# A change to a kernel

A Trainium2 kernel in raw Bass. Each change is traced through the code before it is run; then its result is given, and at the end why.

## The inputs

From the reference program:

~~~python
kernel_name = 'mk_conv_preact_d4_conv_nchw16_r4_758e38'
~~~

The reference program's inputs, by name, type and shape:

~~~text
x: float32 [8, 16, 128, 128]
L0_conv_weights: float32 [16, 16, 3, 3]
L0_conv_biases: float32 [16]
L2_conv_weight: float32 [16, 16, 3, 3]
L3_conv_K: float32 [3, 3, 16, 16]
~~~

## The kernel

This version passes the check below. Parts that the changes do not touch are left out, as marked.

~~~python
import concourse.bass as bass
import numpy as np
from concourse import mybir
from contextlib import ExitStack
B, C, H, W = 8, 16, 128, 128
G = 8
GC = C // G
EPS = 1e-5
TAPS = 3
WIN = 8
OUT_ROWS = WIN - TAPS + 1
NBLK = -(-H // OUT_ROWS)
LAST_ROW = H + 1 - WIN
OP = OUT_ROWS * C
FULL = (NBLK - 1) * OUT_ROWS
SPLIT_G = [(0, 4), (4, 4), (8, 4), (12, 4), (16, 4), (20, 2)]
NG = len(SPLIT_G)
WN = TAPS * OP
NMAT = 4
# ... lines 20 to 28 left out
K_EDGE = K_HOT + G
# ... lines 30 to 33 left out
def shape_constants():
    c = np.zeros((128, K_ALL), np.float32)
    q = np.arange(128)
    row, ch = q // C, q % C
# ... lines 38 to 51 left out
    tap = np.zeros((128, TAPS, OUT_ROWS), np.float32)
# ... lines 53 to 62 left out
def at(per, b, n=0):
    return b * per + n
# ... lines 65 to 68 left out
def build(nc, x, w0, b0, w2, w3, consts, y, rows_dram):
# ... lines 70 to 72 left out
    with ctx:
# ... lines 74 to 77 left out
        def sem(name):
            return ctx.enter_context(nc.semaphore(name))
# ... lines 80 to 86 left out
        edge_keep = cst[:, K_EDGE:K_EDGE + 2]
# ... lines 88 to 95 left out
        s_zero = sem("window_edges_zeroed")
        s_toep = sem("stationary_step_done")
        class Conv:
            def __init__(self, name, weights, d=None):
# ... lines 100 to 110 left out
                self.bn = sb(f"bn_{name}", [128, NBLK // 3 + 1, 6])
                self.s_win = sem(f"win_{name}_loaded")
                self.s_stat = sem(f"stat_{name}_ready")
# ... lines 114 to 120 stand in the diff
                self.s_acc = sem(f"acc_{name}_ready")
                self.s_out = sem(f"out_{name}_ready")
                self.s_chain = sem(f"chain_{name}")
        class Lodger:
            def __init__(self, name, own, host):
                self.name, self.base = name, own.base
                self.win, self.d, self.out, self.w, self.scaled = host.win, host.d, host.out, host.w, host.scaled
                self.col = sb(f"col_{name}", [128, 16])
# ... lines 129 to 134 stand in the diff
        cD = Conv("D", w3, cA.d)
        cA1 = Lodger("A1", cA, cC)
        s_pad = sem("pad_C_ready")
        bias = sb("bias", [OP, 1])
        x1 = sb("x1", [H, C, W])
        x2 = sb("x2", [H, C, W])
        DN = sb("DN", [H, C, W])
        st = sb("st", [128, G, 6])
        st_C = sb("st_C", [128, G, 6])
        dev_C = sb("dev_C", [128, 2, G * 2])
        x1_dram = nc.dram_tensor("x1_dram", (H, C, W), f32, kind="Internal").ap()
# ... lines 146 to 151 left out
        V = [sb(f"V{ch}", [128, NMAT, 128]) for ch in range(NCHK)]
        U = [sb(f"U{ch}", [128, NMAT, 128]) for ch in range(NCHK)]
# ... lines 154 to 158 left out
        conv_ps = [pb(f"conv_ps{i}", [128, 4, W]) for i in range(2)]
# ... lines 160 to 169 left out
        sC_bn, sC_sum, sC_ve, sC_sd = (sem(f"rows_C_{n}") for n in ("stat", "sum", "var", "sqrt"))
        s_chainB = sem("chain_B")
        s_chainC = sem("chain_rows_C")
# ... lines 173 to 192 left out
        s_xs = sem("x2_stored")
        s_x2 = sem("x2_ready")
        s_ycol = sem("y_column_ready")
# ... lines 196 to 205 stand in the diff
        n_xs_sp, n_x = windows_of(SP_X), windows_of(POOL_X)
        n_x1d, n_x1 = NG + 1, 2
        n_xs = NCHK + 2
# ... lines 209 to 211 left out
        def load_x(eng, b, g):
            second = isinstance(b, int) and b == 1
            win = (cA1 if second else cA).win
            by_sp, by_pool = (s_xsp1, s_xpool1) if second else (s_xsp, cA.s_win)
            if second:
                eng.wait_ge(s_zero, 2)
            else:
                wait(eng, cA.s_dl, at(NG, b - 1, g + 1))
            k0, kn = SPLIT_G[g]
            for k in range(k0, k0 + kn):
                h0 = window_row(k)
                lo, hi = max(h0, 0), min(h0 + WIN, H)
                eng.dma_start(win[(lo - h0) * C:(hi - h0) * C, k, :],
                              x[bass.ds(b, 1), :, lo:hi, :].rearrange("b c h w -> (b h) c w"))\
                    .then_inc(by_sp if g in SP_X else by_pool, 16)
        def store_x1(sp, b):
            wait(sp, s_x1, at(16 * n_x1, b))
            second = isinstance(b, int) and b == 1
            out = (cA1 if second else cA).out
            for g, (k0, kn) in enumerate(SPLIT_G):
                sp.wait_ge(cA.s_out, at(NG, b, g + 1))
                regular = min(kn, NBLK - 1 - k0)
                rows = x1_dram[OUT_ROWS * k0:OUT_ROWS * (k0 + regular), :, :]
                sp.dma_start(rows.rearrange("(k r) c w -> (r c) k w", r=OUT_ROWS),
                             out[:, k0:k0 + regular, :]).then_inc(s_x1d, 16)
                if regular < kn:
                    first_row = FULL - (LAST_ROW + 1)
                    sp.dma_start(x1_dram[FULL:H, :, :].rearrange("h c w -> (h c) w"),
                                 out[first_row * C:OP, NBLK - 1, :]).then_inc(s_x1d, 16)
        def load_x1(sp, b):
            wait(sp, s_keep, at(1, b))
            wait(sp, s_U, at(NCHK, b - 1, 2))
            sp.wait_ge(s_x1d, at(16 * n_x1d, b, 16 * n_x1d))
            for c0 in (0, C // 2):
                sp.dma_start(x1[:, c0:c0 + C // 2, :], x1_dram[:, c0:c0 + C // 2, :]).then_inc(s_x1, 16)
# ... lines 247 to 256 left out
        def load_x2(sp, b, g):
# ... lines 258 to 262 left out
            k0, kn = SPLIT_G[g]
# ... lines 264 to 284 left out
        n_tail = [3, 3, 5]
        def windows_from_windows_last(sp):
            o, w, last = cC.out, cD.win, NBLK - 1
            wait(sp, cD.s_dl, at(NG, B - 1))
            for (k0, k1, groups), s in zip(TAIL, s_tail):
# ... lines 290 to 294 left out
                sp.dma_start(w[(WIN - 1) * C:, k0:b1, :], o[0:C, k0 + 1:b1 + 1, :]).then_inc(s, 16)
            above = window_row(last) - OUT_ROWS * (last - 1)
            below = OUT_ROWS * last - (LAST_ROW + 1)
            sp.dma_start(w[0:C, last, :], o[above * C:(above + 1) * C, last - 1, :]).then_inc(s_tail[-1], 16)
            sp.dma_start(w[(WIN - 1) * C:, last - 1, :], o[below * C:(below + 1) * C, last, :])\
                .then_inc(s_tail[-1], 16)
        def store_y(sp, b, groups=range(NG), done=None):
            done = done or s_y
            def rows(lo, hi):
                return y[bass.ds(b, 1), :, lo:hi, :].rearrange("b c h w -> (b h) c w")
            wait(sp, s_ycol, at(1, b, 1))
            if 0 in groups:
                sp.dma_start(rows(H - 1, H), cC.out[OP - C:OP, NBLK - 1, :]).then_inc(s_yrow, 16)
            for g in groups:
                k0, kn = SPLIT_G[g]
                wait(sp, cD.s_out, at(NG, b, g + 1))
                for k in reversed(range(k0, k0 + kn)):
                    if k < NBLK - 1:
                        sp.dma_start(rows(OUT_ROWS * k, OUT_ROWS * (k + 1)), cD.out[:, k, :]).then_inc(done, 16)
                    else:
                        first = FULL - (LAST_ROW + 1)
                        sp.dma_start(rows(FULL, H - 1), cD.out[first * C:OP - C, k, :]).then_inc(done, 16)
# ... lines 317 to 320 left out
        class Chain:
            def __init__(self, eng, s, per, b, done=0):
                self.eng, self.s, self.per, self.b, self.n = eng, s, per, b, done
            def __call__(self, ins):
                self.n += 1
                ins.then_inc(self.s, 1)
                self.eng.wait_ge(self.s, at(self.per, self.b, self.n))
# ... lines 328 to 334 stand in the diff
        def shares(dve, link, c, b, main, last):
            rows, j = (OP, 2) if is_tail(c, b) else (128, 0)
            link(dve.tensor_tensor(col(c, PART, rows=rows), last, share[0:rows, j + 1:j + 2], ALU.mult))
            dve.scalar_tensor_tensor(col(c, SUM, rows=rows), main, share[0:rows, j:j + 1],
                                     col(c, PART, rows=rows), ALU.mult, ALU.add).then_inc(c.s_stat, 1)
        def win_stats_1(dve, c, b, *parts):
            n, last = (n_x3 if c is cD else n_x), NBLK // 3
            tail = is_tail(c, b)
            rows, src = (OP, cC.out) if tail else (128, c.win)
            for part in parts:
                turn = b if c is cD or (isinstance(b, int) and b == 0) else b - 1
                if c is cA1 and part < 2:
                    dve.wait_ge(*((s_xsp1, 16 * n_xs_sp), (s_xpool1, 16 * n))[part])
                elif c is cA and part == 0:
                    dve.wait_ge(s_xsp, at(16 * n_xs_sp, turn, 16 * n_xs_sp))
                elif not tail and c is not cA1 and part == (1 if c is cA else 0):
                    dve.wait_ge(c.s_win, at(16 * n, turn, 16 * n))
                for j in (range(3), range(3, 6), range(6, last), ())[part]:
                    if tail:
                        dve.wait_ge(cC.s_out, at(NG, b, (3 * j + 2) // SPLIT_G[0][1] + 1))
                    dve.bn_stats(c.bn[0:rows, j, :], src[:, 3 * j:3 * j + 3, :])
                if part == 2:
                    link = Chain(dve, c.s_chain, NWIN, b)
                    link(dve.bn_stats(c.bn[0:rows, last, :], src[:, NBLK - 1, :]))
                    dve.memset(col(c, SPARE), 0.0)
                    dve.bn_aggr(c.mv[0:rows, 0, :], c.bn[0:rows, 0:last, :])
                    link(dve.bn_aggr(c.mv[0:rows, 1, :], c.bn[0:rows, last, :]))
                if part == 3:
                    link = Chain(dve, c.s_chain, NWIN, b, NWIN_1 - 1)
                    shares(dve, link, c, b, c.mv[0:rows, 0, 0:1], c.mv[0:rows, 1, 0:1])
                    assert link.n == NWIN_1
        def win_stats_2(dve, c, b):
            link = Chain(dve, c.s_chain, NWIN, b, NWIN_1)
            rows = OP if is_tail(c, b) else 128
# ... lines 369 to 371 left out
            link(dve.tensor_scalar(dev2, c.mv[0:rows, :, 0], col(c, MEAN, rows=rows), None, ALU.subtract))
            link(dve.tensor_tensor(dev2, dev2, dev2, ALU.mult))
            link(dve.tensor_tensor(dev2, dev2, c.mv[0:rows, :, 1], ALU.add))
# ... lines 375 to 414 stand in the diff
            k0, kn = SPLIT_G[g]
            dve.wait_ge(c.s_dh, at(NG, b, g + 1))
            dve.scalar_tensor_tensor(c.d[:, 1, k0:k0 + kn, 1:W + 1], c.win[:, k0:k0 + kn, :], col(c, MEAN),
                                     c.d[:, 0, k0:k0 + kn, 1:W + 1].bitcast(f32),
                                     ALU.subtract, ALU.subtract).then_inc(c.s_dl, 1)
        def high_parts(act, c, b, g):
            k0, kn = SPLIT_G[g]
            if c is cD:
                if isinstance(b, int) and b + 2 >= B:
# ... lines 424 to 438 stand in the diff
                if c is cA:
                    wait(act, cD.s_acc, at(NG, b - 2))
            if c is cC and g < 2:
# ... lines 442 to 447 stand in the diff
            rows = OP if is_tail(c, b) else 128
            pe.wait_ge(c.s_stat, at(2, b, 1))
            pe.matmul(win_ps[:, 0:1], same_group[0:rows, :], col(c, SUM, rows=rows), start=True, stop=True)\
                .then_inc(c.s_sum, 1)
        def win_var(pe, c, b):
            rows = OP if is_tail(c, b) else 128
# ... lines 454 to 456 left out
        def row_stats_1(dve, rows, st, s_bn, g0, g1):
            for g in range(g0, g1):
                ins = dve.bn_stats(st[:, g, :], rows[:, GC * g:GC * (g + 1), :])
            if g1 == G:
                ins.then_inc(s_bn, 1)
        def row_stats_2(dve, link, st, dev, s_bn, s_sum, t, b):
            mean = t[:, 0, :]
# ... lines 464 to 472 left out
            dve.tensor_tensor(sq, sq, halves[:, :, 2], ALU.add).then_inc(s_bn, 1)
        def row_sums(st):
            return row_ps[:, 0:4 * G] if st is not st_C else win_ps[:, 320:320 + 4 * G]
        def row_stats_3(dve, link, b):
# ... lines 477 to 479 left out
            dve.tensor_scalar(tB[:, 2, :], tB[:, 4, :], EPS, None, ALU.add).then_inc(sB_ve, 1)
        def row_mean(pe, st, s_bn, s_sum, b):
            pe.wait_ge(s_bn, at(2, b, 1))
            pe.matmul(row_sums(st)[:, 0:2 * G], ones_mean[:, :],
                      st[:, :, :].rearrange("p g (a t) -> p (g a) t", t=3)[:, :, 1],
                      start=True, stop=True).then_inc(s_sum, 1)
        def row_var(pe, st, dev, s_bn, s_sum, b):
            pe.wait_ge(s_bn, at(2, b, 2))
            pe.matmul(row_sums(st)[:, 2 * G:4 * G], ones_var[:, :], dev[:, 1, :], start=True, stop=True)\
                .then_inc(s_sum, 1)
# ... lines 490 to 497 stand in the diff
                pe.wait_ge(s_V0, at(NCHK, b + 1, 2 + g + 1))
# ... lines 499 to 511 stand in the diff
            act.wait_ge(c.s_acc, at(NG, b, g + 1))
            if g == 0:
                if c is cA and not (isinstance(b, int) and b == 0):
                    act.wait_ge(s_x1d, at(16 * n_x1d, b))
                if c is cC and isinstance(b, int) and b == 0:
                    act.wait_ge(s_x1d, 2 * 16 * n_x1d)
                if c is cC:
                    wait(act, cD.s_win, at(16 * n_x3, b))
                    wait(act, s_ycol, at(1, b))
                    wait(act, s_yrow, at(16, b))
                if c is cD:
                    wait(act, s_y, at(16 * n_y, b))
            wn = W - 1 if c is cD else W
            act.activation(c.out[:, k0:k0 + kn, 0:wn], conv_ps[g % 2][0:OP, 0:kn, 0:wn], ACT.Identity,
                           bias=col(c, OUTB, rows=OP)).then_inc(c.s_out, 1)
# ... lines 527 to 534 left out
        def y_column(pool, i):
            pool.wait_ge(cC.s_out, at(NG, i, NG))
            wait(pool, s_y, at(16 * n_y, i))
            copy_column(pool, cD.out[:, :, W - 1:W], cC.out[:, :, W - 1:W]).then_inc(s_ycol, 1)
# ... lines 539 to 548 left out
        def sp_cycle(sp, i, prev, nxt, nxt2):
            if prev:
                windows_from_windows(sp, i - 1)
# ... lines 552 to 560 stand in the diff
            store_x2(sp, i, 3)
            store_x2_edges(sp, i)
# ... lines 563 to 569 stand in the diff
                pe.wait_ge(s_E, at(NCHK, b, ch - 1))
            for m in range(NMAT):
                ins = pe.matmul(R_ps[s][:, m, :], DN[:, NMAT * ch + m, :], DN[:, NMAT * ch + m, :],
                                start=True, stop=True)
            ins.then_inc(s_Gr, 1)
        def pe_norms(pe, b, prev, nxt):
            wait(pe, s_x2, at(NCHK, b))
            for ch in range(NCHK):
# ... lines 578 to 580 left out
                if ch >= 2:
                    if isinstance(b, int) and b < 2:
                        pe.wait_ge(cA.s_out, at(NG, 1, NG + ch - 3))
                    else:
                        pe.wait_ge(cD.s_out, at(NG, b - 2, NG + ch - 3))
# ... lines 586 to 591 stand in the diff
                    conv_group(pe, cC, b - 1, g, None, True)
                if g == 2:
# ... lines 594 to 599 left out
                              start=True, stop=True).then_inc(s_nB, 1)
        def products(pe, out, lhsT, rhs, done):
# ... lines 602 to 610 stand in the diff
                if r > 0:
                    pe.wait_ge(s_x2, at(NCHK, b, ch - 1))
                products(pe, V_ps[s], RX[s], V[ch], s_Vp)
        def pe_power(pe, b, r, k):
            for s in range(2):
                pe.wait_ge(s_R, at(per_R, b, n_R(r, k - 1, s)))
                products(pe, R_ps[s], (RY, RY, RZ)[k - 1][s], (RY, RY2, RZ)[k - 1][s], s_Rp)
        def pe_apply(pe, b, r, j):
            for s in range(2):
# ... lines 620 to 623 left out
                    pe.wait_ge((s_E, s_C3)[j - 2], at(NCHK, b, ch + 1))
                pe.wait_ge(s_V, at(per_V, b, n_V(r, j - 1, s)))
# ... lines 626 to 638 stand in the diff
                if j < 3:
                    pe_gram(pe, i, j + 1)
            for g in range(NG):
                if prev and nxt:
                    conv_group(pe, cA, i + 1, g, (cC, i - 1))
                if prev and nxt and g == 3:
                    win_mean(pe, cD, i - 1)
                if prev and nxt and g == 4:
# ... lines 647 to 681 stand in the diff
                conv_group(pe, cD, i, g, (cC, i))
        def act_sqrt(act, s_ve, s_sd, out, in_, b):
            act.wait_ge(s_ve, at(1, b, 1))
            act.activation(out, in_, ACT.Sqrt).then_inc(s_sd, 1)
        def act_norms(act, b, prev, nxt):
# ... lines 687 to 692 stand in the diff
            for g in range(NG):
                if prev and g < 2:
                    high_parts(act, cC, b - 1, 2 + 2 * g)
# ... lines 696 to 701 left out
        def act_U(act, b, ch):
            act.wait_ge(s_sc, at(1, b, 1))
            for m in range(NMAT):
                ins = act.activation(U[ch][:, m, :], V[ch][:, m, :], ACT.Copy,
                                     scale=scl[:, 3, NMAT * ch + m:NMAT * ch + m + 1])
            ins.then_inc(s_V0s, 1)
        def act_DN(act, b, ch):
# ... lines 709 to 711 left out
            for g in range(ch * NMAT // GC, (ch + 1) * NMAT // GC):
                ins = act.activation(DN[:, GC * g:GC * (g + 1), :], x1[:, GC * g:GC * (g + 1), :], ACT.Identity,
                                     bias=tB[:, 0, g:g + 1], scale=-1.0)
            ins.then_inc(s_DN, 1)
        def win_sqrt(act, c, b):
            act_sqrt(act, c.s_ve, c.s_sd, col(c, SD), col(c, VE), b)
        def keep_x1(act, b):
            wait(act, s_xs, at(16 * n_xs, b))
# ... lines 720 to 725 stand in the diff
                if k == 0:
                    act_U(act, i, 0)
# ... lines 728 to 734 stand in the diff
                    high_parts(act, cA, i + 1, g)
            keep_x1(act, i)
            act_U(act, i, 2)
            act_U(act, i, 3)
            if prev and nxt:
                for g in range(NG):
# ... lines 741 to 743 left out
                    if g == 5:
                        high_parts(act, cD, i - 1, 1)
                        win_sqrt(act, cD, i - 1)
# ... lines 747 to 758 stand in the diff
                    act_DN(act, i + 1, 0)
                    act_DN(act, i + 1, 1)
                if nxt and g == 3:
                    act_DN(act, i + 1, 2)
# ... lines 763 to 771 stand in the diff
            i = B - 1
            for g in range(2, NG):
# ... lines 774 to 779 stand in the diff
            for g in range(NG):
                conv_out(act, cD, i, g)
        NROW_B = 4
        perB = NROW_B + 8
        perRC = 14
        def dve_norms(dve, b, prev, nxt):
# ... lines 786 to 792 left out
            for ch in range(NCHK):
                dve.wait_ge(s_V0, at(NCHK, b, ch + 1))
                ins = dve.tensor_reduce(sums[:, 1, NMAT * ch:NMAT * (ch + 1)], V[ch][:, :, :],
                                        AX.X, ALU.add, apply_absolute_value=True)
            ins.then_inc(s_abs, 1)
# ... lines 798 to 823 left out
        def dve_R0(dve, b, ch):
# ... lines 825 to 828 left out
            for m in range(NMAT):
                ins = dve.scalar_tensor_tensor(RX[s][:, m, :], R_ps[s][:, m, :],
# ... lines 831 to 833 left out
        def dve_step(dve, b, r, j, s):
            ch = 2 * r + s
            dve.wait_ge(s_Vp, at(per_Vp, b, n_Vp(r, j, s)))
            if j == 0:
                dve.wait_ge(s_V0s, at(NCHK, b, ch + 1))
                if ch == 0:
                    dve.wait_ge(s_sc, at(1, b, 1))
                for m in range(NMAT):
                    ins = dve.scalar_tensor_tensor(V[ch][:, m, :], V_ps[s][:, m, :],
                                                   scl[:, 2, NMAT * ch + m:NMAT * ch + m + 1],
                                                   U[ch][:, m, :], ALU.mult, ALU.add)
                ins.then_inc(s_V, 1)
            elif j < APPLIED - 1:
                dve.wait_ge(s_V, at(per_V, b, n_V(r, 0, s)))
                dve.tensor_tensor(VT[s][:, :, :], V_ps[s][:, :, :], V[ch][:, :, :], ALU.add).then_inc(s_V, 1)
            else:
                dve.wait_ge(s_U, at(NCHK, b, ch + 1))
                if ch == 0:
                    wait(dve, s_xs, at(16 * n_xs, b))
                dve.tensor_tensor(x2[:, NMAT * ch:NMAT * (ch + 1), :], V_ps[s][:, :, :],
                                  U[ch][:, :, :], ALU.add).then_inc(s_x2, 1)
        def dve_z_z2(dve, b, r):
            for s in range(2):
                dve.wait_ge(s_R, at(per_R, b, n_R(r, 3, s)))
                dve.tensor_tensor(RX[s][:, :, :], R_ps[s][:, :, :], RZ[s][:, :, :], ALU.add).then_inc(s_E, 1)
        def dve_rows_C_mean(dve, link, b):
# ... lines 860 to 862 left out
            dve.tensor_scalar(col(cC, NEG), col(cC, MEAN), -1.0, None, ALU.mult).then_inc(cC.s_fix, 1)
            link(dve.tensor_copy(col(cC, OUTB), col(cC, MEAN)))
        def dve_rows_C_var(dve, link, b):
            dve.wait_ge(sC_sum, at(2, b, 2))
            link(dve.tensor_reduce(tC[:, 4, :], row_sums(st_C)[:, 2 * G:4 * G].rearrange("p (g a) -> p g a", a=2),
                                   AX.X, ALU.add))
            link(dve.tensor_tensor(pick[:, 1, :], tC[:, 4, :], onehot, ALU.mult))
            link(dve.tensor_reduce(col(cC, T2), pick[:, 1, :], AX.X, ALU.add))
            dve.tensor_scalar(col(cC, VE), col(cC, T2), EPS, None, ALU.add).then_inc(sC_ve, 1)
# ... lines 872 to 878 stand in the diff
            link(dve.reciprocal(tB[:, 5, :], tB[:, 3, :]))
            link(dve.tensor_tensor(tB[:, 1, :], tB[:, 2, :], tB[:, 5, :], ALU.mult))
            link(dve.tensor_tensor(tB[:, 4, :], tB[:, 1, :], tB[:, 3, :], ALU.add))
        def stationary(dve, c, dy):
# ... lines 883 to 885 left out
            dve.tensor_tensor(
# ... lines 887 to 889 left out
                ALU.mult).then_inc(s_toep, 1)
            dve.wait_ge(s_toep, n)
            if dy:
                dve.tensor_tensor(base, base, tmp, ALU.add).then_inc(s_toep, 1)
                dve.wait_ge(s_toep, n + 1)
        def dve_cycle(dve, i, prev, nxt, nxt2):
            middle = prev and nxt
# ... lines 897 to 917 stand in the diff
                low_parts(dve, cA, i + 1, 0)
                dve_step(dve, i, 0, 3, 0)
                dve_step(dve, i, 0, 3, 1)
# ... lines 921 to 931 left out
            else:
                dve_R0(dve, i, 2)
                dve_step(dve, i, 0, 3, 0)
                dve_R0(dve, i, 3)
                dve_step(dve, i, 0, 3, 1)
# ... lines 937 to 950 stand in the diff
                row_stats_1(dve, x2, st_C, sC_bn, 0, G // 2)
            dve_z_z2(dve, i, 1)
            dve_step(dve, i, 1, 1, 0)
            dve_step(dve, i, 1, 1, 1)
            if nxt:
# ... lines 956 to 968 stand in the diff
                link_B = Chain(dve, s_chainB, perB, i + 1)
                row_stats_1(dve, x1, st, sB_bn, G // 2, G)
# ... lines 971 to 982 left out
            if prev:
                low_parts(dve, cD, i - 1, 5)
            if nxt:
# ... lines 986 to 992 stand in the diff
                low_parts(dve, cC, B - 1, g)
# ... lines 994 to 1006 stand in the diff
                k0, kn = SPLIT_G[g]
                pool.wait_ge(cC.s_dl, at(NG, b, g + 1))
                d = cC.d[:, :, k0:k0 + kn, :]
                copy_column(pool, d[:, :, :, 0:1], d[:, :, :, W:W + 1].bitcast(f32))
                copy_column(pool, d[:, :, :, W + 1:W + 2], d[:, :, :, 1:2].bitcast(f32)).then_inc(s_pad, 1)
        def pool_add(pool, b, ch):
# ... lines 1013 to 1016 left out
            pool.tensor_tensor(U[ch][:, :, :], V[ch][:, :, :], kept[:, NMAT * ch:NMAT * (ch + 1), :],
                               ALU.add).then_inc(s_U, 1)
        def pool_powers(pool, b, r):
            def y_y2(s):
                pool.wait_ge(s_R, at(per_R, b, n_R(r, 1, s)))
                pool.tensor_tensor(RC[s][:, :, :], RY[s][:, :, :], RY2[s][:, :, :], ALU.add).then_inc(s_half, 1)
            def y_y2_z(s):
                pool.wait_ge(s_R, at(per_R, b, n_R(r, 2, s)))
                pool.wait_ge(s_half, at(NCHK, b, 2 * r + s + 1))
                pool.tensor_tensor(RC[s][:, :, :], RC[s][:, :, :], RZ[s][:, :, :], ALU.add).then_inc(s_C3, 1)
# ... lines 1027 to 1050 left out
        def load_taps(sp, c):
            sp.dma_start(c.compact[:, :, :, :].rearrange("p y x c -> p (y x c)"),
                         bass.AP(tensor=c.weights.tensor, offset=c.weights.offset,
                                 ap=[[0, WIN], [TAPS * TAPS * C, C], [1, TAPS * TAPS * C]]))\
                .then_inc(s_wld if c is cA else s_wrest, 16)
        @block.sync
        def _(sp):
# ... lines 1058 to 1070 stand in the diff
            for g in SP_X:
# ... lines 1072 to 1077 stand in the diff
        @block.gpsimd
        def _(pool):
            pool.wait_ge(s_zero, 1)
            for g in POOL_X:
                load_x(pool, 0, g)
            pool.memset(ones_mean[:, :], 1.0 / (GC * W)).then_inc(s_init, 1)
            pool.memset(ones_var[:, :], 1.0 / (GC * H * W)).then_inc(s_init, 1)
            pool.memset(ones_all[:, :], 1.0).then_inc(s_init, 1)
            for c in (cA, cA1):
                pool.memset(c.d[:, :, :, 0:1].bitcast(f32), 0.0).then_inc(s_init, 1)
                pool.memset(c.d[:, :, :, W + 1:W + 2].bitcast(f32), 0.0).then_inc(s_init, 1)
# ... lines 1089 to 1093 left out
            pool_pads(pool, B - 1, 2, 3, 4, 5)
            y_column(pool, B - 1)
            store_y(pool, B - 1, POOL_Y, s_y_pool)
# ... lines 1097 to 1102 stand in the diff
            for g in range(NG):
                conv_out(act, cA, 0, g)
                if g == 3:
# ... lines 1106 to 1121 left out
            act_end(act)
        def first_convs(dve):
            win_stats_1(dve, cA, 0, 0, 1, 2, 3)
# ... lines 1125 to 1138 stand in the diff
            for c in (cA, cA1, cD):
                dve.memset(c.win[:, 0, :], 0.0)
                dve.memset(c.win[:, NBLK - 1, :], 0.0).then_inc(s_zero, 1)
# ... lines 1142 to 1196 left out
~~~

## The check

Each version is built for the chip and then run in the instruction-level simulator with its race detector on. The run must end, and the outputs must be finite and agree with the reference within bounds. A version can fail by a data race, a semaphore race, a deadlock, NaN or inf, wrong values, a read of memory that it has not written, or a refusal by the build. The simulator fills memory that was never written with NaN and refuses most reads of bytes that still belong to an earlier tile.

## Change 1, to the kernel above

~~~diff
--- before.py
+++ after.py
@@ -114,7 +114,8 @@
                 self.s_sum = sem(f"sum_{name}_ready")
                 self.s_ve = sem(f"var_{name}_ready")
                 self.s_sd = sem(f"sqrt_{name}_ready")
-                self.s_fix = sem(f"win_{name}_fixed")
+                self.s_fix = sem(f"win_{name}_mean_ready")
+                self.s_edge = sem(f"win_{name}_edge_set")
                 self.s_w = sem(f"w_{name}_ready")
                 self.s_dh = sem(f"dh_{name}_ready")
                 self.s_dl = sem(f"dl_{name}_ready")
@@ -129,6 +130,7 @@
                 self.mv = sb(f"mv_{name}", [128, 2, 2])
                 self.bn = sb(f"bn_{name}", [128, NBLK // 3 + 1, 6])
                 self.s_stat, self.s_sum, self.s_ve, self.s_sd = own.s_stat, own.s_sum, own.s_ve, own.s_sd
+                self.s_edge = own.s_edge
                 self.s_fix, self.s_w, self.s_dh, self.s_dl = own.s_fix, own.s_w, own.s_dh, own.s_dl
                 self.s_acc, self.s_out, self.s_chain = own.s_acc, own.s_out, own.s_chain
         cA, cC = Conv("A", w0), Conv("C", w2)
@@ -196,10 +198,10 @@
         s_y = sem("y_stored")
         s_yrow = sem("y_last_row_stored")
         s_y_pool = sem("y_stored_by_pool")
-        s_first, s_last = sem("first_window_fixed"), sem("last_window_fixed")
         s_tail = [sem(f"last_win_D{p}_loaded") for p in range(3)]
         block = ctx.enter_context(nc.Block())
         SP_X, POOL_X = (0, 1, 2, 5), (3, 4)
+        SP_X01, ACT_X01 = (0, 1), (2, 5)
         SP_Y, POOL_Y = (0, 2, 4, 5), (1, 3)
         def windows_of(groups):
             return sum(SPLIT_G[g][1] for g in groups)
@@ -328,7 +330,7 @@
         MEAN, NEG, VE, SD, T1, T2, INV, OUTB, DEV, ADD, SPARE, PART, SUM = 0, 1, 2, 3, 4, 5, 6, 7, 8, 10, 12, 13, 14
         def col(c, j, n=1, rows=128):
             return c.col[0:rows, j:j + n]
-        NWIN_1, NWIN_2, NWIN_3 = 3, 8, 3
+        NWIN_1, NWIN_2, NWIN_3 = 3, 7, 3
         NWIN = NWIN_1 + NWIN_2 + NWIN_3 + 2
         def is_tail(c, b):
             return c is cD and isinstance(b, int) and b == B - 1
@@ -375,40 +377,31 @@
             shares(dve, link, c, b, col(c, DEV, rows=rows), col(c, DEV + 1, rows=rows))
             link(dve.tensor_scalar(col(c, ADD, 2), edge_drop, col(c, MEAN), None, ALU.mult))
             link(dve.tensor_scalar(col(c, NEG), col(c, MEAN), -1.0, None, ALU.mult))
-            if is_tail(c, b):
-                dve.wait_ge(s_tail[0], 16 * n_tail[0])
-            first = dve.tensor_scalar(c.win[:, 0, :], c.win[:, 0, :], edge_keep[:, 0:1], col(c, ADD),
-                                      ALU.mult, ALU.add)
-            if is_tail(c, b):
-                first.then_inc(s_first, 1)
             if c is not cD:
-                link(dve.tensor_tensor(col(c, OUTB, rows=OP), col(c, MEAN, rows=OP), bias[:, :], ALU.add))
+                dve.tensor_tensor(col(c, OUTB, rows=OP), col(c, MEAN, rows=OP), bias[:, :], ALU.add)\
+                    .then_inc(c.s_fix, 1)
             else:
-                link(dve.tensor_copy(col(c, OUTB), col(c, MEAN)))
-            if is_tail(c, b):
-                dve.wait_ge(s_first, 1)
-                dve.memset(col(c, SPARE), 0.0).then_inc(c.s_fix, 1)
-            else:
-                last_window(dve, c).then_inc(c.s_fix, 1)
+                if is_tail(c, b):
+                    dve.wait_ge(c.s_out, at(NG, b))
+                dve.tensor_copy(col(c, OUTB), col(c, MEAN)).then_inc(c.s_fix, 1)
             assert link.n == NWIN_1 + NWIN_2
-        def last_window(dve, c):
-            return dve.tensor_scalar(c.win[:, NBLK - 1, :], c.win[:, NBLK - 1, :], edge_keep[:, 1:2],
-                                     col(c, ADD + 1), ALU.mult, ALU.add)
         def win_stats_3(dve, c, b):
             link = Chain(dve, c.s_chain, NWIN, b, NWIN_1 + NWIN_2)
             dve.wait_ge(c.s_sum, at(2, b, 2))
             dve.tensor_scalar(col(c, VE), win_ps[:, 1:2], EPS, None, ALU.add).then_inc(c.s_ve, 1)
             dve.wait_ge(c.s_sd, at(1, b, 1))
             half_rsqrt(dve, link, col(c, INV), col(c, VE), col(c, SD), col(c, T1))
-        def win_weights(dve, c, b):
-            conv_weights(dve, Chain(dve, c.s_chain, NWIN, b, NWIN - 2), c, b, col(c, INV))
-        def conv_weights(dve, link, c, b, inv):
+        def win_weights(dve, c, b, split=False):
+            conv_weights(dve, Chain(dve, c.s_chain, NWIN, b, NWIN - 2), c, b, col(c, INV), split)
+        def conv_weights(dve, link, c, b, inv, split):
             if c is not cA1:
                 wait(dve, c.s_acc, at(NG, b))
             if c is cC and isinstance(b, int) and b == 0:
                 dve.wait_ge(cA.s_acc, 2 * NG)
             link(dve.scalar_tensor_tensor(c.scaled[:, :], c.base[:, :], inv, residual, ALU.mult, ALU.add))
             link(dve.tensor_copy(c.w[:, 0, :], c.scaled[:, :]))
+            if split:
+                low_parts(dve, c, b, 0)
             dve.tensor_tensor(c.w[:, 1, :], c.scaled[:, :], c.w[:, 0, :].bitcast(f32), ALU.subtract)\
                 .then_inc(c.s_w, 1)
         def low_parts(dve, c, b, g):
@@ -424,15 +417,17 @@
                     act.wait_ge(cA.s_acc, at(NG, B))
                 else:
                     act.wait_ge(cA.s_acc, at(NG, b + 2, g + 1))
+            if is_tail(c, b) and g == 0:
+                act.wait_ge(s_tail[0], 16 * n_tail[0])
             if is_tail(c, b) and g == 2:
                 act.wait_ge(s_tail[1], 16 * n_tail[1])
             if is_tail(c, b) and g == 4:
                 act.wait_ge(s_tail[2], 16 * n_tail[2])
-            if is_tail(c, b) and g == 5:
-                act.wait_ge(s_last, 1)
+            if is_tail(c, b):
+                act.wait_ge(c.s_acc, at(NG, b - 1, g + 1))
             if g == 0:
                 act.wait_ge(c.s_fix, at(1, b, 1))
-                if c is not cA1:
+                if c is not cA1 and not is_tail(c, b):
                     wait(act, c.s_acc, at(NG, b))
                 if c is cC and isinstance(b, int) and b == 0:
                     act.wait_ge(cA.s_acc, 2 * NG)
@@ -442,6 +437,11 @@
                 act.wait_ge(s_first_C[g], at(16, b, 16))
             if c is cC and g == 2:
                 act.wait_ge(c.s_win, at(16 * n_x2, b, 16 * n_x2))
+            if c is not cC and g in (0, NG - 1):
+                e, k = (0, 0) if g == 0 else (1, NBLK - 1)
+                act.activation(c.win[:, k, :], c.win[:, k, :], ACT.Identity, bias=col(c, ADD + e),
+                               scale=edge_keep[:, e:e + 1]).then_inc(c.s_edge, 1)
+                act.wait_ge(c.s_edge, at(2, b, e + 1))
             act.activation(c.d[:, 0, k0:k0 + kn, 1:W + 1], c.win[:, k0:k0 + kn, :], ACT.Identity,
                            bias=col(c, NEG)).then_inc(c.s_dh, 1)
         def win_mean(pe, c, b):
@@ -490,8 +490,13 @@
         def conv_group(pe, c, b, g, prev, beside=False):
             k0, kn = SPLIT_G[g]
             if g == 0:
-                pe.wait_ge(c.s_w, at(1, b, 1))
-            pe.wait_ge(c.s_dl, at(NG, b, g + 1))
+                if c is cC:
+                    pe.wait_ge(s_chainC, at(perRC, b, perRC))
+                else:
+                    pe.wait_ge(c.s_chain, at(NWIN, b, NWIN))
+                pe.wait_ge(c.s_dh, at(NG, b, 1))
+            else:
+                pe.wait_ge(c.s_dl, at(NG, b, g + 1))
             if c is cC:
                 pe.wait_ge(s_pad, at(NG, b, g + 1))
             if beside and g < 2:
@@ -499,13 +504,25 @@
             elif g >= 2:
                 pe.wait_ge(c.s_out, at(NG, b, g - 1))
             elif prev is not None:
-                pe.wait_ge(prev[0].s_out, at(NG, prev[1], NG - 1 + g))
-            n = 0
-            for dx in range(TAPS):
-                for wp, dp in ((0, 0), (0, 1), (1, 0)):
-                    ins = pe.matmul(conv_ps[g % 2][0:OP, 0:kn, :], c.w[:, wp, dx * OP:(dx + 1) * OP],
-                                    c.d[:, dp, k0:k0 + kn, dx:dx + W], start=n == 0, stop=n == 8)
-                    n += 1
+                pe.wait_ge(prev[0].s_out, at(NG, prev[1], (prev[2] if len(prev) > 2 else NG) - 1 + g))
+            def tap(wp, dp, dx):
+                return pe.matmul(conv_ps[g % 2][0:OP, 0:kn, :], c.w[:, wp, dx * OP:(dx + 1) * OP],
+                                 c.d[:, dp, k0:k0 + kn, dx:dx + W],
+                                 start=(wp, dp, dx) == (0, 0, 0), stop=(wp, dp, dx) == (1, 0, TAPS - 1))
+            if g == 0:
+                for dx in range(TAPS):
+                    tap(0, 0, dx)
+                pe.wait_ge(c.s_dl, at(NG, b, 1))
+                for dx in range(TAPS):
+                    tap(0, 1, dx)
+                pe.wait_ge(c.s_w, at(1, b, 1))
+                for dx in range(TAPS):
+                    ins = tap(1, 0, dx)
+            else:
+                for dx in range(TAPS):
+                    tap(0, 0, dx)
+                    tap(0, 1, dx)
+                    ins = tap(1, 0, dx)
             ins.then_inc(c.s_acc, 1)
         def conv_out(act, c, b, g):
             k0, kn = SPLIT_G[g]
@@ -552,9 +569,12 @@
             if prev and nxt2:
                 for g in SP_X:
                     load_x(sp, i + 2, g)
+            if not prev:
+                store_x1(sp, i + 1)
+                load_x1(sp, i + 1)
             store_x2(sp, i, 0)
             store_x2(sp, i, 1)
-            if nxt:
+            if nxt and prev:
                 store_x1(sp, i + 1)
                 load_x1(sp, i + 1)
             store_x2(sp, i, 2)
@@ -563,7 +583,7 @@
             for g in range(NG):
                 load_x2(sp, i, g)
             if prev:
-                store_y(sp, i - 1)
+                store_y(sp, i - 1, range(NG if nxt else NG - 1))
         def pe_gram(pe, b, ch):
             s = ch % 2
             if ch >= 2:
@@ -586,6 +606,10 @@
                 for m in range(NMAT):
                     ins = pe.transpose(T_ps[ch][:, m, :], DN[:, NMAT * ch + m, :], ident)
                 ins.then_inc(s_T, 1)
+                if isinstance(b, int) and b == 1 and ch == 0:
+                    row_mean(pe, st_C, sC_bn, sC_sum, 0)
+                if isinstance(b, int) and b == 1 and ch == 1:
+                    row_var(pe, st_C, dev_C, sC_bn, sC_sum, 0)
             pe_gram(pe, b, 1)
             for g in range(NG):
                 if prev:
@@ -602,9 +626,11 @@
             for m in range(NMAT):
                 ins = pe.matmul(out[:, m, :], lhsT[:, m, :], rhs[:, m, :], start=True, stop=True)
             ins.then_inc(done, 1)
-        def pe_square(pe, b, r):
+        def pe_square(pe, b, r, mean=None):
             for s in range(2):
                 ch = 2 * r + s
+                if mean and s == 1:
+                    win_mean(pe, *mean)
                 pe.wait_ge(s_R0, at(NCHK, b, ch + 1))
                 products(pe, R_ps[s], RX[s], RX[s], s_Rp)
                 pe.wait_ge(s_V0, at(NCHK, b, ch + 1))
@@ -626,13 +652,11 @@
                 products(pe, V_ps[s], (RZ2, RX, RC)[j - 1][s], V[ch] if j == 1 else VT[s], s_Vp)
         def pe_cycle(pe, i, prev, nxt, nxt2):
             pe_norms(pe, i, prev, nxt)
-            pe_square(pe, i, 0)
-            if prev and nxt:
-                win_mean(pe, cA, i + 1)
+            pe_square(pe, i, 0, (cA, i + 1) if prev and nxt else None)
             pe_power(pe, i, 0, 1)
-            pe_power(pe, i, 0, 2)
             if prev and nxt:
                 win_var(pe, cA, i + 1)
+            pe_power(pe, i, 0, 2)
             pe_power(pe, i, 0, 3)
             for j in range(1, APPLIED):
                 pe_apply(pe, i, 0, j)
@@ -647,35 +671,37 @@
                     win_var(pe, cD, i - 1)
             beside = (cA, i + 1) if nxt else (cC, i - 1)
             pe_square(pe, i, 1)
+            pe_power(pe, i, 1, 1)
             if not nxt:
                 win_mean(pe, cD, i - 1)
-            pe_power(pe, i, 1, 1)
             pe_power(pe, i, 1, 2)
+            pe_power(pe, i, 1, 3)
             if not nxt:
                 win_var(pe, cD, i - 1)
-            pe_power(pe, i, 1, 3)
             pe_apply(pe, i, 1, 1)
             if prev and nxt:
                 conv_group(pe, cD, i - 1, 0, beside)
             pe_apply(pe, i, 1, 2)
             pe_apply(pe, i, 1, 3)
-            for g in range(1 if nxt else 0, NG):
+            for g in range(1 if nxt else 0, NG if nxt else NG - 1):
                 if prev:
                     conv_group(pe, cD, i - 1, g, beside)
                 if nxt and g == 2:
                     row_mean(pe, st, sB_bn, sB_sum, i + 1)
                 if nxt and g == 2 and not prev:
                     row_var(pe, st, dev, sB_bn, sB_sum, i + 1)
-                if g == (3 if nxt else 2):
+                if prev and g == (3 if nxt else 2):
                     row_mean(pe, st_C, sC_bn, sC_sum, i)
                 if nxt and g == 4 and prev:
                     row_var(pe, st, dev, sB_bn, sB_sum, i + 1)
-                if g == (4 if nxt else 3):
+                if prev and g == (4 if nxt else 3):
                     row_var(pe, st_C, dev_C, sC_bn, sC_sum, i)
         def pe_end(pe):
             i = B - 1
             for g in range(NG):
-                conv_group(pe, cC, i, g, (cD, i - 1))
+                conv_group(pe, cC, i, g, (cD, i - 1, NG - 1))
+            pe.wait_ge(cC.s_out, at(NG, i, NG))
+            conv_group(pe, cD, i - 1, NG - 1, None)
             win_mean(pe, cD, i)
             win_var(pe, cD, i)
             for g in range(NG):
@@ -687,6 +713,8 @@
             for ch in range(NCHK):
                 act.wait_ge(s_T, at(NCHK, b, ch + 1))
                 act.activation(V[ch][:, :, :], T_ps[ch][:, :, :], ACT.Copy).then_inc(s_V0, 1)
+                if isinstance(b, int) and b == 1 and ch == 1:
+                    act_sqrt(act, sC_ve, sC_sd, col(cC, SD), col(cC, VE), 0)
             if isinstance(b, int) and b == 1:
                 high_parts(act, cC, 0, 0)
                 high_parts(act, cC, 0, 1)
@@ -720,6 +748,7 @@
             c1 = NMAT * NCHK // 2
             act.activation(x2[:, c1:C, :], x1[:, c1:C, :], ACT.Copy).then_inc(s_keep, 1)
         def act_cycle(act, i, prev, nxt, nxt2):
+            middle = prev and nxt
             act_norms(act, i, prev, nxt)
             for k in range(POWERS):
                 act_step(act, i, 0, k, 0)
@@ -728,7 +757,7 @@
                 act_step(act, i, 0, k, 1)
                 if k == 0:
                     act_U(act, i, 1)
-                if prev and nxt and k == 2:
+                if prev and nxt and k == 1:
                     win_sqrt(act, cA, i + 1)
             if prev and nxt:
                 for g in range(NG):
@@ -747,12 +776,12 @@
             for k in range(POWERS):
                 act_step(act, i, 1, k, 0)
                 act_step(act, i, 1, k, 1)
-                if k == 2 and not nxt:
+                if k == 3 and not nxt:
                     win_sqrt(act, cD, i - 1)
             if prev:
                 for g in range(2 if nxt else 0, NG):
                     high_parts(act, cD, i - 1, g)
-            for g in range(NG):
+            for g in range(NG if nxt else NG - 1):
                 if prev:
                     conv_out(act, cD, i - 1, g)
                 if nxt and g == 2:
@@ -763,9 +792,11 @@
                     act_DN(act, i + 1, 3)
                 if nxt and g == 4:
                     act_sqrt(act, sB_ve, sB_sd, tB[:, 3, :], tB[:, 2, :], i + 1)
-                if g == (4 if nxt else 3):
+                if prev and g == (4 if nxt else 3):
                     act_sqrt(act, sC_ve, sC_sd, col(cC, SD), col(cC, VE), i)
-            if prev:
+                if not nxt and g >= 3:
+                    high_parts(act, cC, i, g - 3)
+            if middle:
                 high_parts(act, cC, i, 0)
                 high_parts(act, cC, i, 1)
         def act_end(act):
@@ -774,6 +805,7 @@
                 high_parts(act, cC, i, g)
             for g in range(NG):
                 conv_out(act, cC, i, g)
+            conv_out(act, cD, i - 1, NG - 1)
             win_sqrt(act, cD, i)
             for g in range(NG):
                 high_parts(act, cD, i, g)
@@ -872,7 +904,7 @@
         def dve_rows_C_weights(dve, link, b):
             dve.wait_ge(sC_sd, at(1, b, 1))
             half_rsqrt(dve, link, col(cC, INV), col(cC, VE), col(cC, SD), col(cC, T1))
-            conv_weights(dve, link, cC, b, col(cC, INV))
+            conv_weights(dve, link, cC, b, col(cC, INV), True)
             assert link.n == perRC, link.n
         def dve_rows_B_end(dve, link, b):
             dve.wait_ge(sB_sd, at(1, b, 1))
@@ -897,21 +929,18 @@
             dve_norms(dve, i, prev, nxt)
             if middle:
                 win_stats_1(dve, cA, i + 1, 2, 3)
+                win_stats_2(dve, cA, i + 1)
             dve_step(dve, i, 0, 0, 0)
-            if middle:
-                win_stats_2(dve, cA, i + 1)
             dve_step(dve, i, 0, 0, 1)
             if middle:
                 win_stats_3(dve, cA, i + 1)
-            if not nxt:
-                win_stats_1(dve, cD, i - 1, 0)
             dve_z_z2(dve, i, 0)
             dve_step(dve, i, 0, 1, 0)
             dve_step(dve, i, 0, 1, 1)
             if middle:
                 win_weights(dve, cA, i + 1)
             if not nxt:
-                win_stats_1(dve, cD, i - 1, 1)
+                win_stats_1(dve, cD, i - 1, 0)
             dve_step(dve, i, 0, 2, 0)
             dve_step(dve, i, 0, 2, 1)
             if middle:
@@ -937,14 +966,11 @@
                 if nxt2:
                     win_stats_1(dve, cA, i + 2, 0)
             if not nxt:
-                win_stats_1(dve, cD, i - 1, 2, 3)
+                win_stats_1(dve, cD, i - 1, 1, 2, 3)
             dve_step(dve, i, 1, 0, 0)
+            dve_step(dve, i, 1, 0, 1)
             if not nxt:
                 win_stats_2(dve, cD, i - 1)
-            dve_step(dve, i, 1, 0, 1)
-            if not nxt:
-                win_stats_3(dve, cD, i - 1)
-                win_weights(dve, cD, i - 1)
             if nxt2:
                 win_stats_1(dve, cA, i + 2, 1)
             if nxt:
@@ -956,13 +982,17 @@
                 dve.wait_ge(s_x1, at(16 * n_x1, i + 1, 16 * n_x1))
                 row_stats_1(dve, x1, st, sB_bn, 0, G // 2)
             else:
-                low_parts(dve, cD, i - 1, 0)
+                win_stats_3(dve, cD, i - 1)
             dve_step(dve, i, 1, 2, 0)
             dve_step(dve, i, 1, 2, 1)
-            if prev:
+            if not nxt:
+                win_weights(dve, cD, i - 1, True)
+            if middle:
                 low_parts(dve, cD, i - 1, 1)
             dve_step(dve, i, 1, 3, 0)
             dve_step(dve, i, 1, 3, 1)
+            if not nxt:
+                low_parts(dve, cD, i - 1, 1)
             if prev:
                 low_parts(dve, cD, i - 1, 2)
             if nxt:
@@ -986,7 +1016,6 @@
                 row_stats_3(dve, link_B, i + 1)
             dve_rows_C_var(dve, link, i)
             dve_rows_C_weights(dve, link, i)
-            low_parts(dve, cC, i, 0)
             low_parts(dve, cC, i, 1)
         def dve_end(dve):
             for g in range(2, NG):
@@ -994,13 +1023,8 @@
             win_stats_1(dve, cD, B - 1, 0, 1, 2, 3)
             win_stats_2(dve, cD, B - 1)
             win_stats_3(dve, cD, B - 1)
-            win_weights(dve, cD, B - 1)
-            for g in range(NG):
-                if g == 4:
-                    dve.wait_ge(s_tail[2], 16 * n_tail[2])
-                    last_window(dve, cD).then_inc(s_last, 1)
-                if g == 5:
-                    dve.wait_ge(s_last, 1)
+            win_weights(dve, cD, B - 1, True)
+            for g in range(1, NG):
                 low_parts(dve, cD, B - 1, g)
         def pool_pads(pool, b, *groups):
             for g in groups:
@@ -1058,13 +1082,13 @@
             sp.dma_start(cst[:, :], consts).then_inc(s_cst, 16)
             load_taps(sp, cA)
             sp.wait_ge(s_zero, 1)
-            for g in SP_X:
+            for g in SP_X01:
                 load_x(sp, 0, g)
             load_taps(sp, cC)
             load_taps(sp, cD)
             sp.dma_start(bias[:, :], bass.AP(tensor=b0.tensor, offset=b0.offset,
                                              ap=[[0, OUT_ROWS], [1, C], [1, 1]])).then_inc(s_wrest, 16)
-            for g in SP_X:
+            for g in SP_X01:
                 load_x(sp, 1, g)
             store_x1(sp, 0)
             load_x1(sp, 0)
@@ -1072,6 +1096,7 @@
                 load_x(sp, 2, g)
             cycles(sp, sp_cycle)
             windows_from_windows_last(sp)
+            store_y(sp, B - 2, (NG - 1,))
             store_y(sp, B - 1, SP_Y)
             sp.wait_ge(s_y, 16 * (n_y * B - windows_of(POOL_Y)))
             sp.wait_ge(s_yrow, 16 * B)
@@ -1097,6 +1122,11 @@
             pool.wait_ge(s_y_pool, 16 * windows_of(POOL_Y))
         @block.scalar
         def _(act):
+            act.wait_ge(s_zero, 1)
+            for g in ACT_X01:
+                load_x(act, 0, g)
+            for g in ACT_X01:
+                load_x(act, 1, g)
             win_sqrt(act, cA, 0)
             for g in range(NG):
                 high_parts(act, cA, 0, g)
@@ -1125,14 +1155,14 @@
             dve.wait_ge(s_wrest, 16 * 3)
             win_stats_2(dve, cA, 0)
             win_stats_3(dve, cA, 0)
-            win_weights(dve, cA, 0)
-            for g in range(NG):
+            win_weights(dve, cA, 0, True)
+            for g in range(1, NG):
                 low_parts(dve, cA, 0, g)
             win_stats_1(dve, cA1, 1, 0, 1, 2, 3)
             win_stats_2(dve, cA1, 1)
             win_stats_3(dve, cA1, 1)
-            win_weights(dve, cA1, 1)
-            for g in range(NG):
+            win_weights(dve, cA1, 1, True)
+            for g in range(1, NG):
                 low_parts(dve, cA1, 1, g)
         @block.vector
         def _(dve):
~~~

### Trace

1. The diff, in order.
- `s_edge` is new per Conv and shared by Lodger; `s_first` and `s_last` go.
- `SP_X01` and `ACT_X01` split the image 0 and 1 loads between SP and ACT.
- `NWIN_2` goes 8 to 7. `win_stats_2` loses both edge fixes, and `s_fix` moves to the OUTB write.
- `conv_weights` gains `split`, with `low_parts(...,0)` between the two halves of `c.w`.
- `high_parts` fixes windows 0 and 21 on ACT and has new tail waits.
- `conv_group` starts group 0 on `s_chain`/`s_chainC` and `s_dh`, then `s_dl`, then `s_w`. `prev` may have a third field.
- `store_x1`/`load_x1` move earlier in SP cycle 0. `store_y` of image 6 leaves out group 5 until later.
- The row statistics of C for image 0 move into `pe_norms(1)`, with the sqrt in `act_norms(1)`.
- Win mean, var and sqrt positions shift in PE, ACT and DVE.
- In the last cycle conv D of image 6 stops at group 4; group 5 moves to `pe_end`/`act_end`.

2. Edge fix on ACT: who orders it? ADD is written through `link`, and OUTB then raises `s_fix`; ACT waits `at(1, b, 1)` at g 0. The activation computes keep*win + ADD, as the removed `tensor_scalar` did. Window 0 raises `s_edge` to 2b+1 and window 21 to 2b+2, each waited before the read by the same engine. cA1 shares the counter at b=1 and gets 3 and 4. DVE's `low_parts` waits `s_dh`, which follows. The `[128,1]` scale and bias are legal on ScalarE, by the Trainium skill's activation page. Closed.

3. Chain counts: one link (OUTB) becomes a plain increment, so 8 to 7 agrees with the assert. NWIN is 3+7+3+2 = 15. `win_weights` starts at 13 and its two links end at 15, the second being the copy into `c.w[:,0,:]`. For C the copy is link `perRC` = 14. So group 0's first three taps have their high weights, the second three have the low data after `s_dl`, and the last three have `c.w[:,1,:]` after `s_w`. Start falls on the first tap and stop on the ninth. Holds.

4. Loads from two queues: SP brings groups 0 and 1, ACT groups 2 and 5, all into `s_xsp` or `s_xsp1`. DVE waits for the whole `16*n_xs_sp`, so no partial count is read as complete. The ACT loads follow `s_zero` 1 for image 0 and 2 for image 1. Image 2's loads wait on `cA.s_dl` of image 1, after those counts were consumed. No fault here.

5. Cycle 0 and image 1: does moving C's row mean and variance make a cycle? PE transposes chunk 0 of image 1, which needs `act_DN(1,0)`; that precedes every C sqrt on ACT. After it comes `row_mean(st_C)`, and after chunk 1 `row_var`. ACT copies V0 for chunks 0 and 1, then takes the sqrt. Chunks 2 and 3 need `cA.s_out` 11 and 12, from the opening convs. Then `high_parts(cC,0,0)` frees DVE's split `low_parts`. The exact DVE order of lines 971 to 982 is left out; the printed lines show no cycle.

6. Tail of D, image 7: `high_parts` waits `c.s_acc` at 36+g+1, so the deferred group 5 is finished before the shared d of that group is overwritten. OUTB waits `c.s_out` 42, so the late `conv_out(cD, 6, 5)` still reads the old bias. `conv_weights` waits `s_acc` 42. SP stores group 5 of image 6 after the tail windows, and `conv_out` of image 7 waits `s_y` for the full count. These close.

7. PSUM banks at the seam between the last cycle and `pe_end`. `conv_ps[g % 2]` gives cD image 6: g 0 bank 0, g 1 bank 1, g 2 bank 0, g 3 bank 1, g 4 bank 0. The run now stops at five groups. Next comes `conv_group(pe, cC, i, g, (cD, i - 1, NG - 1))`: cC g 0 writes `conv_ps[0]` and g 1 writes `conv_ps[1]`. The wait is `at(NG, prev[1], (prev[2] ...) - 1 + g)`:
- g 0: 36 + 5 - 1 + 0 = 40, which means `conv_out` of groups 0 to 3 is done.
- g 1: 41, which means groups 0 to 4 are done.
The last reader of bank 0 is `conv_out(cD, 6, 4)`, whose increment is the 41st. So cC g 0 waits one short. With six groups the same formula gave 5 for bank 0 (group 4) and 6 for bank 1 (group 5), which matched; with an odd count the parities cross.

8. Does another wait of cC g 0 imply the 41st? ACT's order at g 3 is: `conv_out(cD,6,3)`, `act_sqrt` of C, `high_parts(cC,7,0)`; at g 4: `conv_out(cD,6,4)`, then `high_parts(cC,7,1)`.
- `s_chainC` 7*14+14 derives from the C sqrt, before `conv_out` 4.
- `cC.s_dh` at 43 is raised by `high_parts(cC,7,0)`, before `conv_out` 4.
- `s_pad` 43 derives from `cC.s_dl` 43, which derives from that `s_dh`.
- `s_dl` 43 and `s_w` follow the DVE chain only.
- PE's own last wait, in conv cD g 4, was `c.s_out` at 36+3 = 39.
None reaches past `high_parts(cC,7,0)`. On the pool side, the printed `y_column` waits `cC.s_out` and `s_y`; the count that would include group 4 of image 6 belongs to `y_column(7)`, after the last pads.

9. What the overlap means: PE's start matmul into `conv_ps[0]` is unordered with ACT's read of the same bank and the same partitions. The Trainium skill's PSUM page says a TensorE write beside a ScalarE read in one bank and quadrant is a collision that the hardware does not arbitrate. In time, the DVE chain and the pads probably let ACT finish first, so the values may well come out right; the order is still made by no semaphore, on any schedule.

10. The later seams: cC g 1 waits 41, enough for bank 1. Deferred cD g 5 waits all of `cC.s_out`. cD image 7 g 1 reuses bank 1 after `s_dh` of image 7, which ACT issues after `conv_out(cD,6,5)`. These hold.

11. Weighing: the rest traced is ordered, and no deadlock is visible in print. The one fault is the wait of 40 where bank 0 needs 41. A detector working from ordering should report the bank 0 write against ACT's read; only one that looks at actual overlap in time would miss it. The forecast is a data race on `conv_ps[0]`.

Verdict before the run: it fails with a data race (chance of passing: 12 in 100).

### Result

The version failed with a data race.

~~~text
PsumBankConflict: PSUM bank conflict (core 0): PE WRITE(conv_ps0) and the earlier Activation READ(conv_ps0) both use PSUM bank 0, partitions 0-31, and nothing orders them: the earlier instruction is Activation instruction #697 and engine PE is only synchronized with Activation instructions through #696.
Prior Instruction I-2024 : ACT Activation wait:S[acc_D_ready]>=41 out=[dt.float32@out_D_set+2048:[[2816, 96], [128, 4], [1, 127]]] in=[dt.float32@conv_ps0_set:[[512, 96], [128, 4], [1, 127]], dt.float32@col_D_set+7:[[16, 96], [1, 1]], 1, 0] func=ActivationFunctionType.Identity  update:S[out_D_ready]++1
Current Instruction I-6282 :  PE Matmult wait:S[out_D_ready]>=40 out=[dt.float32@conv_ps0_set:[[512, 96], [1, 512]]] in=[dt.float32r@d_C_set:[[5720, 128], [130, 4], [1, 128]], dt.float32r@w_C_set:[[576, 128], [1, 96]]] start_tensor_calc=True stop_tensor_calc=False tile_size=(128, 128) tile_position=(0, 0) 
~~~

## Trying a fix

Step 7 found it: I-6282 is cC group 0, waiting `out_D_ready` 40; I-2024 is `conv_out(cD, 6, 4)`, the 41st. Five groups end on bank 0, so the repair chooses by parity: 41 for group 0, 40 for group 1. Passing `NG` would demand 42 and deadlock.

~~~diff
--- before.py
+++ after.py
@@ -505,5 +505,6 @@
                 pe.wait_ge(c.s_out, at(NG, b, g - 1))
             elif prev is not None:
-                pe.wait_ge(prev[0].s_out, at(NG, prev[1], (prev[2] if len(prev) > 2 else NG) - 1 + g))
+                count = prev[2] if len(prev) > 2 else NG
+                pe.wait_ge(prev[0].s_out, at(NG, prev[1], count - (count - 1 - g) % 2))
             def tap(wp, dp, dx):
                 return pe.matmul(conv_ps[g % 2][0:OP, 0:kn, :], c.w[:, wp, dx * OP:(dx + 1) * OP],
~~~

The formula gives 5 and 4 for five groups and still 5 and 6 for six, so only the `pe_end` seam changes. The 41st increment needs only cD group 4, which PE issued earlier, and `high_parts(cC, 7, 0)`, which does not wait for this convolution; no cycle follows. Bank 1 was last read by group 3, count 40. The main risk is a second fault hidden behind this one, in the tail of image 7 or in left-out lines. Chance of passing: 84 in 100.

The patched version passed the check.

The run confirms that 41 for group 0 and 40 for group 1 order both banks at this seam; the patched version was not run on a chip. The patch cures the fault and keeps the five-group split; group 0 gives up only its unordered start. The forecast's "needs only" is false: at `g == 3` ACT also passes `act_sqrt` of C before `conv_out(act, cD, 6, 4)`.

## Why change 1 failed

A start matmul into `conv_ps[g % 2]` must follow the last read of that bank. The rule comes from the message and from the Trainium skill's PSUM page: the chip neither arbitrates nor stalls such an overlap, so a run on a chip can go wrong where the two meet. Before the change all six groups of image 6 ran first, so the waits were 41 for bank 0 and 42 for bank 1.

The trace in hindsight. The forecast was right, and step 7 decided it; step 8 closed the other routes, and "through #696" agrees with that. One clause of step 8 is false: "`s_dl` 43 and `s_w` follow the DVE chain only". `low_parts` runs `dve.wait_ge(c.s_dh, at(NG, b, g + 1))`, so `s_dl` 43 follows ACT's `s_dh` 43, as that step's own `s_pad` bullet says; the conclusion stands.

Step 9's "probably let ACT finish first" is a guess: the pads for cC may be ready before PE finishes group 4, and then cC g 0 can follow at once. Step 5 leaves part of the DVE order to left-out lines; the patched version, which does not touch that move, ran without a deadlock.

To carry over. When the number of groups in a loop that alternates two PSUM banks by `g % 2` changes, recompute for each bank which group reads it last and compare that with the next user's wait count.
